# A change to a kernel

A Trainium2 kernel in raw Bass. Each change is traced through the code before it is run; then its result is given, and at the end why.

## The inputs

From the reference program:

~~~python
kernel_name = 'mk_xattn_ffn_d4_seqx_r4_1d71c7'
~~~

The reference program's inputs, by name, type and shape:

~~~text
x: float32 [8, 256, 256]
ctx_1024: float32 [8, 120, 256]
mask_BxS2x1_ff1: float32 [8, 120, 1]
mask_Bx1xSxS2_ik1: int32 [8, 1, 256, 120]
mask_BxS2_bk0: bool [8, 120]
mask_SxS2_bk1: bool [256, 120]
L0_xattn_Wk: float32 [256, 256]
L0_xattn_Wv: float32 [256, 256]
L0_xattn_Wq: float32 [256, 256]
L0_xattn_Wo: float32 [256, 256]
L0_ffn_W_in: float32 [2040, 256]
L0_ffn_b_in: float32 [2040]
L0_ffn_W_out: float32 [256, 2040]
L1_xattn_Wv: float32 [16, 16]
L1_xattn_Wk: float32 [16, 16]
L1_xattn_Wq: float32 [16, 16]
L1_ffn_w1: float32 [1024, 256]
L1_ffn_conv_w: float32 [1024, 1, 3]
L1_ffn_conv_b: float32 [1024]
L1_ffn_w2: float32 [256, 1024]
L2_xattn_wq: float32 [256, 256]
L2_xattn_bq: float32 [256]
L2_xattn_wk: float32 [256, 256]
L2_xattn_bk: float32 [256]
L2_xattn_wv: float32 [256, 256]
L2_xattn_bv: float32 [256]
L2_xattn_wo: float32 [256, 256]
L2_xattn_bo: float32 [256]
L2_ffn_w1_w: float32 [1024, 256]
L2_ffn_w1_s: float32 [1024]
L2_ffn_w2_w: float32 [1024, 256]
L2_ffn_w2_s: float32 [1024]
L2_ffn_h1_w: float32 [1024, 1024]
L2_ffn_h1_s: float32 [1024]
L2_ffn_h2_w: float32 [1024, 1024]
L2_ffn_h2_s: float32 [1024]
L2_ffn_w3_w: float32 [256, 1024]
L2_ffn_w3_s: float32 [256]
L3_xattn_Wqkv: float32 [256, 768]
L3_xattn_bqkv: float32 [768]
L3_xattn_Wo: float32 [256, 256]
L3_xattn_bo: float32 [256]
L3_ffn_Wg: float32 [256, 8]
L3_ffn_bg: float32 [8]
L3_ffn_W1: float32 [8, 256, 256]
L3_ffn_b1: float32 [8, 256]
L3_ffn_W2: float32 [8, 256, 256]
L3_ffn_b2: float32 [8, 256]
~~~

## The kernel

This version passes the check below. Parts that the changes do not touch are left out, as marked.

~~~python
from contextlib import ExitStack
import concourse.bass as bass
from concourse import mybir
F32 = mybir.dt.float32
BF16 = mybir.dt.bfloat16
F32R = mybir.dt.float32r
F16 = mybir.dt.float16
I32 = mybir.dt.int32
U8 = mybir.dt.uint8
ALU = mybir.AluOpType
ACT = mybir.ActivationFunctionType
AX = mybir.AxisListType
ds = bass.ds
B, S, D, SK = 8, 256, 256, 120
NT = B * S // 128
PAIRS = B // 2
TT = NT // PAIRS
TOK = TT * 128
K2 = D // 128
TREES, NODES = 8, 255
INNER, LEAVES = 127, 128
HID = 1024
HT = HID // 128
# ... lines 24 to 33 left out
SEEN = (2 * K2 + 2 * HT + 4) // PAIRS
# ... lines 35 to 48 left out
        self.first, self.last = (3, 10) if heads == 16 else (3, 25)
# ... lines 50 to 61 left out
L1X = Layer("l1x", 2, 1, 16, 1.0 / 16.0)
L2X = Layer("l2x", 4, 2, 16, 0.25)
L3X = Layer("l3x", 6, 3, 32, 8.0 ** -0.5).after(L2X)
LAYERS = (L1X, L2X, L3X)
class Signals:
    pass
def build(nc, a, out, phases=8):
# ... lines 69 to 77 left out
    def put(name, shape, dt, at=None):
        at = cursor if at is None else at
        t = nc.alloc_sbuf_tensor_at(name, shape, dt, offset=at[0])
        at[0] += size(shape, dt)
        assert at[0] <= limit, (name, at[0], limit)
        return t
# ... lines 84 to 87 left out
    m32 = put("m32", [128, TT, SK], I32)
    ident = put("ident", [128, 128], F32)
    identb = put("identb", [128, 128], BF16)
    ones = put("ones", [128, 128], F32)
# ... lines 92 to 98 left out
    veps = put("veps", [128, TT], F32)
    rstd = put("rstd", [128, TT], F32)
    nmean = put("nmean", [128, TT], F32)
    nmr = put("nmr", [128, TT], F32)
    mhalf = put("mhalf", [128, TT], F32)
    ceps = put("ceps", [128, TT], F32)
    tokm = put("tokm", [128, B], F32)
    negb = put("negb", [128, TREES], F32)
# ... lines 107 to 114 stand in the diff
    at = [r1]
    wkvo = put("wkvo", [128, K2, 512], F32, at)
    wqT0 = put("wqT0", [128, K2, D], F32, at)
    winT = put("winT", [128, K2, TREES * NODES], F32, at)
    woutT = put("woutT", [128, 2 * TREES, D], F32, at)
    end1 = at[0]
    at = [r1]
    wq3 = put("wq3", [128, K2, D], F32, at)
# ... lines 123 to 141 left out
    placei = put("placei", [128, NT], I32, at)
# ... lines 143 to 151 left out
    jtab = put("jtab", [1, 2, JOBS], I32, at)
# ... lines 153 to 183 left out
    yT = put("yT", [128, K2, TOK], F32, [at[0] - HT * TOK * 4])
# ... lines 185 to 200 left out
    seen = put("seen", [128, SEEN, HID], F32, at)
    seen_low = put("seen_low", [128, HID], I32, at)
# ... lines 203 to 284 left out
    jtok = put("jtok", [128, NO], I32, at)
    assert at[0] <= r5
    bank = [es.enter_context(nc.psum_tensor(f"bank{b}", [128, 512], F32)) for b in range(8)]
# ... lines 288 to 290 left out
    ld_x, ld_const, ld_l0, ld_in, ld_out_w, ld_l1, ld_l2, ld_h2, ld_l3 = (
        sem(n) for n in ("ld_x", "ld_const", "ld_l0", "ld_in", "ld_out_w", "ld_l1", "ld_l2", "ld_h2", "ld_l3"))
    ld_h1, w_copied = sem("ld_h1"), sem("w_copied")
    ld_x_rest, ld_l3x = sem("ld_x_rest"), sem("ld_l3x")
    ctx_ready, mask_ready = sem("ctx_ready"), sem("mask_ready")
    filled, wvo_ps, wvo_done, wsum, wsum_ps, wrcp, consts, bias_done = (
        sem(n) for n in ("filled", "wvo_ps", "wvo_done", "wsum", "wsum_ps", "wrcp", "consts", "bias_done"))
    ln_var, ln_rstd, xln_ready, xT_ps, xT_ready, res_done = (
        sem(n) for n in ("ln_var", "ln_rstd", "xln_ready", "xT_ps", "xT_ready", "res_done"))
# ... lines 300 to 302 left out
    Bf = Signals()
    Bf.logits, Bf.dec, Bf.act, Bf.cnt, Bf.msk, Bf.out = (
        sem("b_" + n) for n in ("logits", "dec", "act", "cnt", "msk", "out"))
    Ff = Signals()
    Ff.gate, Ff.silu, Ff.h0, Ff.p1, Ff.h1, Ff.p2, Ff.h2, Ff.out = (
        sem("f_" + n) for n in ("gate", "silu", "h0", "p1", "h1", "p2", "h2", "out"))
    Ff.xs, Ff.m0, Ff.g1, Ff.g2, Ff.down, Ff.yT, Ff.low, Ff.lowsum, Ff.long = (
        sem("f_" + n) for n in ("xs", "m0", "g1", "g2", "down", "yT", "low", "lowsum", "long"))
# ... lines 311 to 324 left out
    X = {}
    for L in (L1X, L2X):
# ... lines 327 to 332 left out
        if L is not L1X:
            s.oT, s.oTs, s.out, s.half, s.bo = (sem(L.name + "_" + n) for n in ("oT", "oTs", "out", "half", "bo"))
        X[L.name] = s
    X["l3x"] = X["l2x"]
# ... lines 337 to 344 left out
    LD_SEEN = 16 * SEEN
# ... lines 346 to 356 left out
    def _(sp):
# ... lines 358 to 360 left out
        sp.dma_start(ident[:], a["ident"]).then_inc(ld_const, 16)
# ... lines 362 to 384 left out
        for w, bd in (("bdq", bdq), ("bdk", bdk), ("bdv", bdv)):
            sp.dma_start(bd[:] if bd is not bdk else bd[:].rearrange("p h n -> p (h n)"), a[w]).then_inc(ld_l1, 16)
# ... lines 387 to 399 left out
        for i in range(PAIRS):
            if i >= 1:
                sp.wait_ge(Ff.low, i)
            for q in range(SEEN):
                sp.dma_start(seen[:, q, :], slices[SEEN * i + q]).then_inc(ld_h1, 16)
        for L in LAYERS:
            if phases <= L.phase:
                break
            s = X[L.name]
            if L is L3X:
# ... lines 410 to 414 left out
            sp.wait_ge(res_done, 4 * L.phase + 1)
            sp.wait_ge(wrcp, 1)
            if L is L3X:
                sp.dma_start(wg[:], kp(a["wg"])).then_inc(ld_l3, 16)
                sp.dma_start(bgB[:], a["bg"].partition_broadcast(128)).then_inc(ld_l3, 16)
            elif L is L1X:
# ... lines 421 to 426 left out
            with sp.Fori(0, PAIRS) as i:
                if L is not L3X:
# ... lines 429 to 434 left out
            if L is L2X and phases > 5:
                sp.wait_ge(mask_ready, 16 * 9)
                sp.wait_ge(res_done, 4 * 5 + 1)
                sp.dma_start(h2w[:], kp(w_in["h2T"])).then_inc(ld_h2, 16)
# ... lines 439 to 452 left out
        for j in range(NB):
            job_weights(j, sp.value_load(jtab[0:1, 1, j:j + 1], min_val=0, max_val=NE - 1))
        sp.wait_ge(Hf.sent, 16 * NT)
        for j in range(JOBS):
            if j >= NB:
                sp.wait_ge(Hf.out, j - NB + 1)
                job_weights(j, sp.value_load(jtab[0:1, 1, j:j + 1], min_val=0, max_val=NE - 1))
            job_rows(j, sp.value_load(jtab[0:1, 0, j:j + 1], min_val=0, max_val=NE * PLACES))
        for load, total in ((ld_x, 16), (ld_x_rest, 16), (ld_const, LD_CONST), (ld_l0, LD_L0), (ld_in, LD_IN), (ld_out_w, LD_OUT),
                            (ld_l1, LD_L1), (ld_l2, LD_L2), (mask_ready, (0, 16 * 5, 16 * 9)[sum(phases > q for q in (2, 4))]),
                            (w_copied, W_COPIED), (ld_h1, PAIRS * LD_SEEN + 64), (ld_h2, 16 if phases > 5 else 0),
# ... lines 464 to 473 left out
    def _(pool):
        pool.memset(mhalf[:], -0.5)
        pool.memset(ceps[:], LN_EPS)
        pool.memset(ones[:], 1.0)
        pool.memset(zeros[:], 0.0)
        pool.drain().then_inc(filled, 1)
        pool.sem_inc(res_done, 1)
        def rstd_of(n, shift=False, route=None):
            pool.wait_ge(ln_var, n)
            pool.tensor_tensor(veps[:], mv[:, :, 1], ceps[:], ALU.add)
            if route is not None:
# ... lines 485 to 489 left out
            if shift:
                pool.drain()
                if route is not None:
                    pool.tensor_copy(cells[:, TT * route:TT * route + TT, D + 3], rstd[:])
                last = pool.tensor_tensor(nmr[:], nmean[:], rstd[:], ALU.mult)
            last.then_inc(ln_rstd, 1)
        rstd_of(1)
        def add_bias(p, i):
            pool.wait_ge(xln_ready, 4 * p + i + 1)
# ... lines 499 to 505 stand in the diff
                    pool.tensor_tensor(rows(i), rows(i), boB[:, p // 2 - 2, :].unsqueeze(1).broadcast_to([128, TT, D]),
                                       ALU.add).then_inc(X["l2x"].bo, 1)
                if p == 2:
                    pool.wait_ge(xln_ready, 4 * p + i + 1)
                rstd_of(i + (4 * p + 2), p in (2, 4))
        pool.wait_ge(res_done, 4 * 6 + 1)
        pool.iota(acc[:, 0, :], pattern=[[PLACES // 128, NE]], base=0, channel_multiplier=0,
# ... lines 513 to 552 left out
    def _(dve):
# ... lines 554 to 572 left out
        def residual(i, half, ps):
            xs = x[:, ds(TT * i + 2 * half, 2), :].rearrange("p t d -> p (t d)")
            return dve.tensor_tensor(xs, xs, ps, ALU.add)
        def low_bits(i, q):
            dve.tensor_scalar(seen_low[:], seen[:, q, :].bitcast(I32), 0xFFF, None, ALU.bitwise_and)
            dve.drain()
            dve.tensor_reduce(lowmax[:, ds(i * SEEN + q, 1)], seen_low[:], AX.X, ALU.max)
        def split(hi, lo, v):
            dve.tensor_scalar(high[:].bitcast(I32), v.bitcast(I32), -4096, None, ALU.bitwise_and)
# ... lines 582 to 588 left out
        dve.tensor_copy(identb[:], ident[:])
        dve.tensor_copy(selm[:], ident[:, 0:SK])
# ... lines 591 to 595 left out
        def magnitudes(n, st):
            dve.wait_ge(ld_l1, LD_L1)
            dve.tensor_reduce(stage_sum[:, n:n + 1], st[:], AX.X, ALU.add, apply_absolute_value=True)
# ... lines 599 to 606 left out
            dve.drain()
        def ternary(n, st, q):
            dve.tensor_scalar(st[:], st[:], stage_ws[:, n:n + 1], MAGIC, ALU.mult, ALU.add)
            dve.drain()
            dve.tensor_scalar(st[:], st[:], MAGIC - 1, MAGIC + 1, ALU.max, ALU.min)
            dve.drain()
            dve.tensor_scalar(q[:].rearrange("p k n -> p (k n)"), st[:], MAGIC, None, ALU.subtract)
            if n == 1:
# ... lines 615 to 621 stand in the diff
                    dve.tensor_scalar(pvo[:, j, :], bank[j][0:SK, D:2 * D], tokm[0:SK, ds(i * 2 + j, 1)], None,
                                      ALU.mult).then_inc(A.pvo, 1)
                norm_rows(0, i)
                for j in range(2):
                    dve.wait_ge(A.g, i * 2 + (j + 1))
                    dve.tensor_copy(gS[:, j, :, :].rearrange("p k n -> p (k n)"), bank[j][:, :]).then_inc(A.gS, 1)
                for h in range(2):
                    dve.wait_ge(A.out, i * 2 + (h + 1))
                    residual(i, h, bank[4 + h][:, :])
                dve.drain().then_inc(res_done, 1)
        if phases > 1:
# ... lines 633 to 639 stand in the diff
                        dve.wait_ge(Bf.act, i * (2 * TREES) + (2 * p + c + 1))
# ... lines 641 to 647 stand in the diff
                    dve.tensor_scalar(dec0[0:INNER, p % 2, :], bank[2 + 2 * (p % 2)][0:INNER, :],
                                      negb[0:INNER, p:p + 1], None, ALU.is_gt).then_inc(Bf.dec, 1)
                    if p >= 1:
                        masked(p - 1)
                    if p == 2:
# ... lines 653 to 661 stand in the diff
                    for q in ((), (), (), (0, 1), (), (2, 3), (), (4, 5))[p]:
                        dve.drain()
                        if q == 0:
                            dve.wait_ge(ld_h1, i * LD_SEEN + LD_SEEN)
                        low_bits(i, q)
                dve.drain().then_inc(Ff.low, 1)
                masked(TREES - 1)
                dve.wait_ge(Bf.out, i + 1)
# ... lines 670 to 677 stand in the diff
            dve.drain()
            ln_stats(p, None)
        def logits_down(r):
            n, lg = ROUTES[r][1], (7, 2)[r]
            dve.wait_ge(Hf.lg, (PAIRS - 1, PAIRS)[r])
            dve.tensor_tensor(gl[:, 0:n, :], bank[lg][:, 0:n * NE].rearrange("p (t e) -> p t e", t=n),
                              bgB[:].unsqueeze(1).broadcast_to([128, n, NE]), ALU.add)
            dve.drain()
            dve.tensor_reduce(gmx[:, 0:n], gl[:, 0:n, :], AX.X, ALU.max)
# ... lines 687 to 689 left out
        def expert_choice(r):
# ... lines 691 to 694 left out
            dve.tensor_reduce(gmx[:, 0:n], gex[:, 0:n, :], AX.X, ALU.max)
            dve.tensor_reduce(gsum[:, 0:n], gex[:, 0:n, :], AX.X, ALU.add)
# ... lines 697 to 703 left out
            dve.tensor_reduce(gsum[:, 0:n], gv[:, 0:n, :], AX.X, ALU.max)
# ... lines 705 to 709 left out
            dve.tensor_reduce(ohsum[:], chosen.rearrange("p t e -> p e t"), AX.X, ALU.add)
            dve.drain()
            dve.tensor_tensor(acc[:, r + 1, :], acc[:, r, :], ohsum[:], ALU.add).then_inc(Hf.acc, 1)
        def places(r):
# ... lines 714 to 719 left out
            dve.tensor_reduce(placef[:, c], place[:, c, :], AX.X, ALU.add)
            dve.drain()
            dve.tensor_copy(placei[:, c], placef[:, c]).then_inc(Hf.place, 1)
        def attention(L):
            s, HG, dh, ph, n = X[L.name], L.hg, L.dh, L.phase, L.units
            K, Q = Kpad[L.name], Q2[L.name]
            rm = rm4 if HG == 4 else rm8
            w, hq = dh + 1, L.quarter
            first_mask = 16 * (5 if L is L2X else 1)
            dve.wait_ge(res_done, 4 * ph + 1)
# ... lines 730 to 736 stand in the diff
            for p in range(2):
                for b in range(2):
                    dve.memset(v2(L, b, p)[:, :, 0, dh:dh + 1], 1.0)
            def mask(k):
                dve.drain()
                if k >= 1:
                    dve.wait_ge(s.mt, TT * (L.c0 + k))
                if L is L3X:
# ... lines 745 to 750 left out
                else:
                    dve.wait_ge(mask_ready, first_mask + 16 * k)
                    for h in range(L.sets):
                        if L is L1X:
# ... lines 755 to 758 left out
            def value_rows(k):
                dve.wait_ge(s.vp, L.c0 + k + 1)
                ps = bank[7 if k else 4][0:SK, :].rearrange("p (b n) -> p b n", b=2)
                if L is L1X:
# ... lines 763 to 780 left out
            def low_queries(j, f):
                for g in (2 * f, 2 * f + 1):
# ... lines 783 to 785 left out
                    if L is L1X:
# ... lines 787 to 794 left out
            def maxima(j, m):
# ... lines 796 to 798 left out
                dve.tensor_reduce(MB[:, t, h0 // 8, SK + h0 % 8:SK + h0 % 8 + 4],
                                  b[:, 0:4 * SK].rearrange("p (h k) -> p h k", h=4), AX.X, ALU.max).then_inc(s.red, 1)
# ... lines 801 to 815 left out
            def consume(sg):
# ... lines 817 to 819 left out
                for t in range(2):
                    last = dve.tensor_reduce(pn[:, t, (sg % 2) * hq * w:(sg % 2 + 1) * hq * w]
                                             .rearrange("p (h d) -> p h d", h=hq), acc[:, t], AX.X, ALU.add)
                last.then_inc(s.pvc, 1)
            def normalise(sg):
# ... lines 825 to 828 left out
                if L is not L1X and i >= 1 and sg % 8 == 1:
# ... lines 830 to 835 left out
                if sg % 8 == 7:
                    if L is L1X:
                        dve.drain()
                        xs = x[:, TT * i:TT * i + TT, :]
                        dve.tensor_tensor(xs, xs, o[:], ALU.add).then_inc(res_done, 1)
# ... lines 841 to 848 left out
            def divide(sg):
                i, b, c0 = sg // 8, sg % 8 // 4, (sg % 4) * (D // 4)
                if L is not L1X and i >= 1 and sg % 8 == 0:
# ... lines 852 to 858 left out
                if sg % 8 == 7:
                    done = dve.drain()
                    if L is L1X:
                        xs = x[:, TT * i:TT * i + TT, :]
                        dve.tensor_tensor(xs, xs, o[:], ALU.add).then_inc(res_done, 1)
                    else:
                        done.then_inc(s.o, 1)
            def projected(i, h):
# ... lines 867 to 869 left out
                residual(i, h, bank[7][:, :]).then_inc(s.half if h == 0 else res_done, 1)
            mask(0)
            value_rows(0)
            for step in range(-n, PAIRS * n + L.projected[1] + 1):
                i, u = step // n, step % n
                ahead, after, before = 0 <= i + 1 < PAIRS, 0 <= i + 2 < PAIRS, 0 <= i - 1 < PAIRS
                if 0 <= step - 2 < PAIRS * n:
                    low_part(step - 2)
                sg, rest = (step - 3) // (n // 8) - 1, (step - 3) % (n // 8)
# ... lines 879 to 883 left out
                sl, rest = (step - 4) // (n // 8) - 1, (step - 4) % (n // 8)
# ... lines 885 to 900 left out
                if L is not L1X and before and u in L.projected:
                    projected(i - 1, L.projected.index(u))
                if 1 <= i + 2 <= PAIRS and u == L.stated:
                    dve.wait_ge(ln_rstd, 4 * ph + i + 2)
                    norm_stats(ph, i + 1)
                if L is L3X and i == PAIRS - 1:
# ... lines 907 to 920 left out
        if phases > 2:
            attention(L1X)
# ... lines 923 to 929 left out
        if phases > 3:
            dve.wait_ge(res_done, 4 * 3 + 1)
            dve.wait_ge(xln_ready, 4 * 3 + 1)
            def quantise_rows(i):
                dve.drain()
                dve.tensor_reduce(amax[:], xln[:], AX.X, ALU.max, apply_absolute_value=True)
# ... lines 936 to 944 left out
                for t in range(TT):
                    dve.tensor_scalar(dg[:, 0, t, :], ident[:], sdq[:, 0, t:t + 1], None, ALU.mult)
                dve.drain().then_inc(Df.xq, 1)
            def tap_weights(t):
                for j in range(3):
                    dve.tensor_scalar(taps[:, t, j, :], ident[:], cw[:, t, j:j + 1], None, ALU.mult)
# ... lines 951 to 966 left out
            def quantise_hidden(i):
                dve.wait_ge(Df.mt, i + 1)
                dve.tensor_reduce(amax[:], bank[7][:, :].rearrange("p (t n) -> p t n", t=TT), AX.X, ALU.max)
# ... lines 970 to 972 left out
                for t in range(TT):
                    dve.tensor_scalar(dg[:, 1, t, :], ident[:], qsc[:, 1, t:t + 1], None, ALU.mult)
# ... lines 975 to 982 left out
            def down_residual(i):
                dve.wait_ge(Df.out, i + 1)
                for t in range(TT):
                    xs = x[:, TT * i + t, :]
                    dve.scalar_tensor_tensor(out=xs, in0=bank[4 + t // 2][:, (t % 2) * D:(t % 2) * D + D],
                                             scalar=sdq[:, 1, t:t + 1], in1=xs, op0=ALU.mult, op1=ALU.add)
                dve.drain().then_inc(res_done, 1)
# ... lines 990 to 1010 left out
            for g in range(TILES3 + HT):
                i, t = g // HT, g % HT
                dve.drain()
                if g < TILES3:
                    if i == 0:
                        tap_weights(t)
                    dequantise(g)
                if 2 <= g < TILES3 + 2:
                    largest(g - 2)
                if t == 0 and i < PAIRS:
# ... lines 1021 to 1027 stand in the diff
                if t == 3 and i >= 1:
                    quantise_hidden(i - 1)
                if t >= 4 and i >= 1:
                    scaled_hidden(HT * (i - 1) + 2 * (t - 4))
                    scaled_hidden(HT * (i - 1) + 2 * (t - 4) + 1)
            down_residual(PAIRS - 1)
        if phases > 4:
            dve.wait_ge(ld_l2, LD_L2)
            dve.tensor_scalar(bias2[:, 2:6], bias2[:, 2:6], L2X.scale, None, ALU.mult)
            dve.tensor_scalar(bias2[:, 8:12], bias2[:, 8:12], L3X.scale, None, ALU.mult)
            dve.drain().then_inc(bias_done, 1)
            attention(L2X)
        if phases > 5:
            def split_inputs(n):
                dve.drain()
                dve.wait_ge(xT_ready, n)
                for k in range(K2):
# ... lines 1045 to 1052 stand in the diff
                                             scalar=s12[:, 1, t:t + 1], in1=raw[:, t % 2, :], op0=ALU.mult,
# ... lines 1054 to 1075 stand in the diff
            dve.wait_ge(Hf.cnt, 1)
            dve.tensor_tensor(counts[:], bank[0][0:1, 0:NE], starts[:], ALU.subtract)
            dve.drain()
            dve.tensor_scalar(counts[:], counts[:], 1.0 / 128, 63.5 / 128, ALU.mult, ALU.add)
            dve.drain()
            dve.tensor_scalar(counts[:], counts[:], MAGIC, None, ALU.add)
            dve.drain()
            dve.tensor_scalar(csum[:, 0, NE:], counts[:], MAGIC, None, ALU.subtract)
# ... lines 1084 to 1091 left out
            dve.tensor_reduce(jexp[:], past[:], AX.X, ALU.add)
            dve.drain()
            dve.tensor_reduce(jrowf[:, 0, :], pasts[:], AX.X, ALU.max)
# ... lines 1095 to 1135 left out
    @block.scalar
    def _(act):
        act.dma_start(anc_in[:], a["anc"].rearrange("p (c n) -> p c n", c=2)).then_inc(ld_const, 16)
        act.dma_start(sel_in[:], a["sel"].rearrange("p (h k) -> p h k", h=8)).then_inc(ld_const, 16)
        def evacuate_xT(n, first=6):
            act.wait_ge(xT_ps, n)
            act.activation(xT[:, 0, :], bank[first][:, :], ACT.Copy)
            act.activation(xT[:, 1, :], bank[first + 1][:, :], ACT.Copy)
# ... lines 1144 to 1150 stand in the diff
                                   scale=tokm[0:SK, ds(i * 2 + j, 1)]).then_inc(A.pk, 1)
                for j in range(2):
                    act.wait_ge(A.kvo, i * 2 + (j + 1))
                    act.activation(kvoS[:, j, :, :].rearrange("p k n -> p (k n)"), bank[2 + j][:, :],
                                   ACT.Copy).then_inc(A.kvoS, 1)
                evacuate_xT(i + 2)
# ... lines 1157 to 1163 stand in the diff
                        if c == 0:
                            act.wait_ge(Bf.dec, i * TREES + (p + 1))
                        if p >= 2:
# ... lines 1167 to 1173 stand in the diff
        def exponentials(r):
            n = ROUTES[r][1]
            act.wait_ge(Hf.gl, r + 1)
            act.activation(gex[:, 0:n, :], gl[:, 0:n, :], ACT.Exp).then_inc(Hf.gex, 1)
        def norm_rows(n):
            act.wait_ge(ln_rstd, n)
            act.wait_ge(xT_ps, n - 1)
            for t in range(TT):
# ... lines 1182 to 1184 left out
        def attention(L):
            s, ph, n = X[L.name], L.phase, L.units
            K, Q, M = Kpad[L.name], Q2[L.name], MBT[L.name]
            rm = rm4 if L.hg == 4 else rm8
            if L is not L1X:
                act.wait_ge(bias_done, 1)
            def keys(k):
# ... lines 1192 to 1194 left out
                for g in range(4):
                    ps = bank[(5 if k else 2) + g // 2][:, (g % 2) * 2 * SK:(g % 2) * 2 * SK + 2 * SK]
                    if L is L1X:
# ... lines 1198 to 1202 left out
            def high_queries(j, f):
                act.wait_ge(s.qp, 2 * (L.c0 + j) + f + 1)
                for g in (2 * f, 2 * f + 1):
                    src = slice(64 * (g % 2), 64 * (g % 2) + 64)
                    if L is L1X:
# ... lines 1208 to 1237 left out
            for step in range(-n, PAIRS * n + L.turned[1] + 1):
                i, u = step // n, step % n
                ahead, before = 0 <= i + 1 < PAIRS, 0 <= i - 1 < PAIRS
                if 0 <= step - 1 < PAIRS * n:
                    exponential(step - 1)
                if 0 <= step - 1 < PAIRS * n:
                    high_part(step - 1)
# ... lines 1245 to 1250 left out
                if L is not L1X and before and u in L.turned:
                    output_columns(i - 1, L.turned.index(u))
                if 1 <= i + 2 <= PAIRS and u == L.normed:
                    norm_rows(4 * ph + i + 3)
                if L is L3X and i == PAIRS - 1:
# ... lines 1256 to 1261 left out
                    if u in (15, 20):
                        evacuate_xT(4 * 7 + 2 + (15, 20).index(u), 5)
# ... lines 1264 to 1267 left out
                if 1 <= i + 2 <= PAIRS and u == L.columned:
                    evacuate_xT(4 * ph + i + 3, 5)
        if phases > 2:
            attention(L1X)
        if phases > 3:
# ... lines 1273 to 1306 left out
            for g in range(TILES3 + HT):
# ... lines 1308 to 1315 left out
                if t == 1 and i == PAIRS:
                    act.wait_ge(xT_ps, 4 * 3 + 5)
                    act.activation(xT[:, 0, :], bank[0][:, :], ACT.Copy)
                    act.activation(xT[:, 1, :], bank[1][:, :], ACT.Copy)
                    act.drain().then_inc(xT_ready, PAIRS)
                if t >= 4 and i >= 1:
                    rounded(HT * (i - 1) + 2 * (t - 4))
                    rounded(HT * (i - 1) + 2 * (t - 4) + 1)
# ... lines 1324 to 1330 stand in the diff
                        act.wait_ge(Ff.h0, i * HT + (t - 1))
                    act.activation(raw[:, t % 2, :], bank[2 * (t % 2)][:, :], ACT.Silu,
                                   scale=s12[:, 0, t:t + 1]).then_inc(Ff.silu, 1)
                for t in range(HT):
                    act.wait_ge(Ff.p1, i * HT + (t + 1))
                    if t < 2:
                        act.wait_ge(Ff.h0, i * HT + (HT - 1 + t))
                    else:
# ... lines 1339 to 1341 left out
                evacuate_xT(i + (4 * 5 + 2))
# ... lines 1343 to 1350 left out
                for c in range(K2):
                    act.wait_ge(Ff.down, i * K2 + (c + 1))
                    act.activation(yT[:, c, :], bank[4 + c][:, :], ACT.Copy, scale=s3c[:, c:c + 1]).then_inc(Ff.yT, 1)
# ... lines 1354 to 1369 left out
        if phases > 7:
            norm_rows(4 * 7 + 4)
            cell_rows(PAIRS - 1)
            evacuate_xT(4 * 7 + 4, 5)
# ... lines 1374 to 1380 left out
    def _(pe):
        def transpose_rows(n, first=6):
            pe.wait_ge(xln_ready, n)
            for k in range(K2):
                for t in range(TT):
                    last = pe.transpose(bank[first + k][:, t * 128:t * 128 + 128], xln[:, t, k * 128:k * 128 + 128],
                                        ident[:])
            last.then_inc(xT_ps, 1)
        def tok(t):
            return slice(t * 128, t * 128 + 128)
# ... lines 1391 to 1400 left out
        if phases > 0:
            for i in range(PAIRS):
                pe.wait_ge(res_done, i + 1)
# ... lines 1404 to 1422 left out
                pe.wait_ge(xT_ready, i + 1)
                for j in range(2):
                    pe.wait_ge(A.gS, i * 2 + (j + 1))
                    for q in range(2):
                        for k in range(K2):
                            last = pe.matmul(bank[4 + j][:, q * D:q * D + D], xT[:, k, tok(2 * j + q)],
                                             gS[:, j, k, :], start=(k == 0), stop=(k == K2 - 1))
                    last.then_inc(A.out, 1)
                transpose_rows(i + 2)
        if phases > 1:
# ... lines 1433 to 1442 stand in the diff
                    p = step
                    if p < TREES:
                        if p >= 2:
                            pe.wait_ge(Bf.act, i * (2 * TREES) + (2 * p - 2))
                        for c, n in ((0, INNER), (1, LEAVES)):
                            w0 = NODES * p + INNER * c
                            for k in range(K2):
                                last = pe.matmul(bank[2 + 2 * (p % 2) + c][0:n, :], winT[:, k, w0:w0 + n], xT[:, k, :],
                                                 start=(k == 0), stop=(k == K2 - 1))
                            last.then_inc(Bf.logits, 1)
                    p = step - 1
                    if 0 <= p < TREES:
                        pe.wait_ge(Bf.dec, i * TREES + (p + 1))
                        if p >= 1:
                            pe.wait_ge(Bf.msk, i * (2 * TREES) + 2 * p)
                        for c, n in ((0, INNER), (1, LEAVES)):
# ... lines 1459 to 1465 stand in the diff
                            for t in range(TT):
                                last = pe.matmul(bank[t // 2][:, (t % 2) * D:(t % 2) * D + D],
                                                 msk0[0:n, p % 2, c, tok(t)], woutT[0:n, 2 * p + c, :],
# ... lines 1469 to 1475 stand in the diff
                pe.wait_ge(ld_l3, LD_L3)
                pe.wait_ge(res_done, 4 * 6 + 1 + PAIRS - 1)
            b, c0 = (2, 0) if p == PAIRS - 1 else (7, TT * p)
            for t in range(TT):
                for k in range(K2):
                    last = pe.matmul(bank[b][:, (c0 + t) * NE:(c0 + t + 1) * NE], xT[:, k, tok(t)], wg[:, k, :],
                                     start=(k == 0), stop=(k == K2 - 1))
# ... lines 1483 to 1492 left out
        def attention(L):
            s, HG, dh, ph, w, n = X[L.name], L.hg, L.dh, L.phase, proj[L.name], L.units
            K, Q, M = Kpad[L.name], Q2[L.name], MBT[L.name]
            def keys(k):
                pe.wait_ge(ctx_ready, 16 * (4 * L.order - 3 + k))
                for g in range(4):
                    f = g // 2
                    for c in ((f,) if L is L1X else range(K2)):
                        lhs = bdk[:, g % 2, :] if L is L1X else w[1][:, c, g * 128:g * 128 + 128]
                        last = pe.matmul(bank[(5 if k else 2) + f][:, (g % 2) * 2 * SK:(g % 2) * 2 * SK + 2 * SK], lhs,
                                         ctxp[:, c, :], start=(L is L1X or c == 0), stop=(L is L1X or c == K2 - 1))
                last.then_inc(s.kp, 1)
            def values_in(k):
                if k >= 1:
                    pe.wait_ge(s.mbt, TT * (L.c0 + k))
                for b in range(2):
                    for f in range(K2):
                        ps = bank[7 if k else 4]
                        if L is L1X:
# ... lines 1512 to 1517 left out
            def queries(j, f):
                if f == 0:
                    pe.wait_ge(xT_ready, 4 * ph + j + 1)
                for k in ((f,) if L is L1X else range(K2)):
                    lhs = bdq[:] if L is L1X else w[0][:, k, f * 128:f * 128 + 128]
                    last = pe.matmul(bank[5 + f][:, :], lhs, xT[:, k, :], start=(L is L1X or k == 0),
                                     stop=(L is L1X or k == K2 - 1))
                last.then_inc(s.qp, 1)
            def approximate(j, m):
# ... lines 1527 to 1536 left out
                pe.matmul(ps, Q[j % 2][:, g, tok(t)], K[j % 2][:, 0, r0:r0 + 4, g, b * SK:b * SK + SK],
# ... lines 1538 to 1540 left out
            def transpose_maxima(j, t):
# ... lines 1542 to 1544 left out
                elif L is not L1X and j >= 2:
                    pe.wait_ge(res_done, 4 * ph + j)
# ... lines 1547 to 1594 left out
            def turn_output(i, k):
# ... lines 1596 to 1599 left out
                for t in range(TT):
                    last = pe.transpose(bank[7][:, tok(t)], o[:, t, k * 128:k * 128 + 128], ident[:])
                last.then_inc(s.oT, 1)
            def project(i, h):
                if h == 0:
                    pe.wait_ge(s.oTs, 2 * (L.c0 + i) + 2)
                else:
                    pe.wait_ge(s.half, L.c0 + i + 1)
                for t in range(2):
                    for k in range(K2):
                        last = pe.matmul(bank[7][:, t * D:t * D + D], oT[:, k, tok(2 * h + t)], w[3][:, k, :],
                                         start=(k == 0), stop=(k == K2 - 1))
                last.then_inc(s.out, 1)
# ... lines 1613 to 1619 stand in the diff
                i, u = step // n, step % n
                ahead, before = 0 <= i + 1 < PAIRS, 0 <= i - 1 < PAIRS
                if 0 <= step < PAIRS * n:
                    scores(step)
                if 0 <= step - 3 < PAIRS * n:
                    values(step - 3)
                if ahead and u in (0, 1):
                    queries(i + 1, u)
# ... lines 1628 to 1630 left out
                if L is not L1X and before and u in L.turned:
                    turn_output(i - 1, L.turned.index(u))
                if L is not L1X and before and u in L.projected:
# ... lines 1634 to 1636 left out
                if L is L3X and i == PAIRS - 1:
# ... lines 1638 to 1647 left out
                if 1 <= i + 2 <= PAIRS and u == L.columned:
                    if i + 2 < PAIRS:
                        pe.wait_ge(s.k32, L.c0 + i + 3)
                    transpose_rows(4 * ph + i + 3, 5)
        if phases > 2:
            attention(L1X)
        if phases > 3:
            def dequant_scales(i):
# ... lines 1656 to 1658 left out
                pe.matmul(bank[6][:, :], ones[:], dg[:, 0, :, :].rearrange("p t n -> p (t n)"), start=True,
# ... lines 1660 to 1668 left out
            def up(g):
# ... lines 1670 to 1674 left out
                for k in range(K2):
                    last = pe.matmul(bank[g % 2][:, :], w1q[:, k, tok(t)], xqT[:, i % 2, k, :], start=(k == 0),
# ... lines 1677 to 1687 left out
            def maxima(i):
# ... lines 1689 to 1691 left out
                for t in range(TT):
                    last = pe.transpose(bank[7][:, tok(t)], mrun[:, i % 2, tok(t)], ident[:])
                last.then_inc(Df.mt, 1)
            def hidden_scales(i):
                pe.wait_ge(Df.dgh, i + 1)
                pe.wait_ge(Df.sB, min(i + 3, PAIRS))
                pe.matmul(bank[6][:, :], ones[:], dg[:, 1, :, :].rearrange("p t n -> p (t n)"), start=True,
                          stop=True).then_inc(Df.qb, 1)
            def down(i):
                if i >= 1:
                    pe.wait_ge(res_done, 4 * 3 + 1 + i)
                for t in range(TT):
                    for k in range(HT):
                        if t == 0:
                            pe.wait_ge(Df.hq, i * HT + (k + 1))
                        last = pe.matmul(bank[4 + t // 2][:, (t % 2) * D:(t % 2) * D + D], hq[:, k, tok(t)],
                                         w2q[:, k, :], start=(k == 0), stop=(k == HT - 1))
                last.then_inc(Df.out, 1)
            pe.wait_ge(res_done, 4 * 3 + 1)
            pe.wait_ge(xT_ready, 4 * 3 + 1)
            dequant_scales(0)
            quantised_columns(0)
            for g in range(TILES3 + HT):
                i, t = g // HT, g % HT
                if g < TILES3:
# ... lines 1717 to 1723 stand in the diff
                    pe.wait_ge(Df.deq, TILES3)
                    for k in range(K2):
                        for q in range(TT):
                            last = pe.transpose(bank[k][:, tok(q)], xln[:, q, k * 128:k * 128 + 128], ident[:])
                    last.then_inc(xT_ps, PAIRS)
                if t == 3 and i >= 1:
                    maxima(i - 1)
                if t == 3 and i < PAIRS - 1:
# ... lines 1732 to 1740 left out
        def parts(ps, w, hi, lo, short, start, stop):
            if short:
                w, hi, lo = w.bitcast(F32R), hi.bitcast(F32R), lo.bitcast(F32R)
            pe.matmul(ps, w, hi, start=start, stop=False)
            return pe.matmul(ps, w, lo, start=False, stop=stop)
        def gates_and_first(i, short):
            for t in range(HT):
                if t >= 2:
                    pe.wait_ge(Ff.m0, i * HT + (t - 1))
                for n, wt in enumerate((f1, f2)):
                    for k in range(K2):
# ... lines 1752 to 1757 stand in the diff
                    pe.wait_ge(Ff.m0, i * HT + HT)
                if t >= 4:
                    pe.wait_ge(Ff.g1, i * HT + (t - 3))
                for k in range(HT):
                    if t == 0:
                        pe.wait_ge(Ff.h0, i * HT + (k + 1))
                    last = parts(bank[[4, 5, 0, 1][t % 4]][:, :], h1w[:, k, tok(t)], hah[:, k, :], hal[k][:],
                                 short, k == 0, k == HT - 1)
                last.then_inc(Ff.p1, 1)
        def second(i, short):
            for t in range(HT):
                if t >= 4:
                    pe.wait_ge(Ff.g2, i * HT + (t - 3))
                if t == 2:
                    pe.wait_ge(Ff.g1, i * HT + HT)
                for k in range(HT):
                    if t == 0:
                        pe.wait_ge(Ff.h1, i * HT + (k + 1))
                    last = parts(bank[[2, 3, 0, 1][t % 4]][:, :], h2w[:, k, tok(t)], hb[:, k, :], hbl[:, k, :],
                                 short, k == 0, k == HT - 1)
                last.then_inc(Ff.p2, 1)
            for k in range(HT):
                for c in range(K2):
                    if c == 0:
                        pe.wait_ge(Ff.h2, i * HT + (k + 1))
                    last = parts(bank[4 + c][:, :], f3[:, k, c * 128:c * 128 + 128], hah[:, k, :], hal[k][:],
                                 short, k == 0, k == HT - 1)
                    if k == HT - 1:
                        last.then_inc(Ff.down, 1)
# ... lines 1787 to 1816 stand in the diff
        def job_transposes(j):
            pe.wait_ge(Hf.norm, j + 1)
            if j >= 2:
                pe.wait_ge(Hf.xT, j - 1)
            for k in range(K2):
                last = pe.transpose(bank[4 + j % 2][:, tok(k)], jxln[:, j % NB, k * 128:k * 128 + 128], ident[:])
            last.then_inc(Hf.xt, 1)
        def job_up(j):
# ... lines 1825 to 1827 left out
            for f in range(K2):
                for k in range(K2):
                    last = pe.matmul(bank[j % 2][:, tok(f)], jw[:, j % NB, W1 + k * D + f * 128:W1 + k * D + f * 128 + 128], jxT[:, j % 3, k, :],
# ... lines 1831 to 1855 left out
def constants():
# ... lines 1857 to 1876 left out
    return {"ident": np.eye(128, dtype=np.float32), "anc": anc.reshape(128, -1), "sel": sel.reshape(128, -1),
            "tgt": tgt, "rm4": rm4, "rm8": rm8,
            "rev": np.broadcast_to(np.arange(NE, 0, -1, dtype=np.float32), (128, NE)).copy()}
def layout(v):
# ... lines 1881 to 1893 left out
    b_in = f["L0_ffn_b_in"].reshape(TREES, NODES)
    bin2 = np.zeros((128, TREES, 2), b_in.dtype)
# ... lines 1896 to 1937 left out
~~~

## The check

Each version is built for the chip and then run in the instruction-level simulator with its race detector on. The run must end, and the outputs must be finite and agree with the reference within bounds. A version can fail by a data race, a semaphore race, a deadlock, NaN or inf, wrong values, a read of memory that it has not written, or a refusal by the build. The simulator fills memory that was never written with NaN and refuses most reads of bytes that still belong to an earlier tile. The race detector takes semaphore waits and drains, with what follows from them, as order. Queue order serves between TensorE's matmuls and transposes, except in the row-tile case below; on another engine it does not order a compute instruction's write after an earlier compute instruction's read, whatever the distance. It also counts as data races, when nothing orders them, two engines on one PSUM bank and 32-partition quadrant, reads included; two matmuls from different row tiles of one tiling mode into one bank and quadrant; and two Pool instructions in which different Q7 cores both read or both write the same 16 partitions, the cores being counted from each operand's start partition. A wait on an engine's compute instruction covers its earlier compute instructions. Most reads of SBUF or PSUM bytes last written under another tensor's name are refused, padding included.

## Change 1, to the kernel above

~~~diff
--- before.py
+++ after.py
@@ -107,8 +107,8 @@
     bin2 = put("bin2", [128, TREES, 2], F32)
     tgt = put("tgt", [128, 2], F32)
     lowmax = put("lowmax", [128, SEEN * PAIRS], F32)
-    lowall = put("lowall", [128, 2], F32)
-    longw = put("longw", [128, 2], I32)
+    lowall = put("lowall", [128, 1], F32)
+    longw = put("longw", [128, 1], I32)
     anc = put("anc", [128, 2, 128], BF16)
     zeros = put("zeros", [128, CELL], F32)
     r1 = cursor[0]
@@ -499,7 +499,7 @@
             pool.tensor_tensor(rows(i), rows(i), boB[:, p // 2 - 2, :].unsqueeze(1).broadcast_to([128, TT, D]),
                                ALU.add).then_inc(X["l2x"].bo, 1)
         for p in range(6):
-            with pool.Fori(0, PAIRS) as i:
+            for i in range(PAIRS):
                 if p == 4:
                     pool.wait_ge(ld_l2, LD_L2)
                     pool.wait_ge(xln_ready, 4 * p + i + 1)
@@ -615,7 +615,7 @@
                 dve.drain().then_inc(wrcp, 1)
         if phases > 0:
             dve.wait_ge(ld_x_rest, 16)
-            with dve.Fori(0, PAIRS) as i:
+            for i in range(PAIRS):
                 norm_stats(0, i)
                 for j in range(2):
                     dve.wait_ge(A.pk, i * 2 + (j + 1))
@@ -633,7 +633,7 @@
             dve.wait_ge(ld_in, LD_IN)
             dve.tensor_scalar(negb[0:INNER, :], bin2[0:INNER, :, 0], -1.0, None, ALU.mult)
             dve.drain()
-            with dve.Fori(0, PAIRS) as i:
+            for i in range(PAIRS):
                 def masked(p):
                     dve.wait_ge(Bf.cnt, i * TREES + (p + 1))
                     for c, n in ((0, INNER), (1, LEAVES)):
@@ -641,7 +641,7 @@
                         dve.scalar_tensor_tensor(out=msk0[0:n, p % 2, c, :], in0=bank[6 + c][0:n, :],
                                                  scalar=tgt[0:n, c:c + 1], in1=act0[0:n, p % 2, c, :],
                                                  op0=ALU.is_equal, op1=ALU.mult).then_inc(Bf.msk, 1)
-                with dve.If(i == 2):
+                if i == 2:
                     weight_scales()
                 for p in range(TREES):
                     dve.wait_ge(Bf.logits, i * (2 * TREES) + (2 * p + 1))
@@ -653,9 +653,9 @@
                         norm_stats(1, i)
                     if p in (4, 6):
                         n, st, q = ((0, stage_w1, w1q), (1, stage_w2, w2q))[p // 2 - 2]
-                        with dve.If(i == 1):
+                        if i == 1:
                             magnitudes(n, st)
-                        with dve.If(i == 2 + n):
+                        if i == 2 + n:
                             ternary(n, st, q)
                     if p == 3:
                         norm_rows(1, i)
@@ -670,8 +670,7 @@
                 for h in range(2):
                     residual(i, h, bank[h][:, :])
                 dve.drain().then_inc(res_done, 1)
-            dve.tensor_reduce(lowall[:, 0:1], lowmax[:, 0:2 * K2 + HT], AX.X, ALU.max)
-            dve.tensor_reduce(lowall[:, 1:2], lowmax[:, 2 * K2 + HT:SEEN * PAIRS], AX.X, ALU.max)
+            dve.tensor_reduce(lowall[:], lowmax[:], AX.X, ALU.max)
             dve.drain().then_inc(Ff.low, 1)
         def route_stats(p):
             dve.wait_ge(ln_rstd, 4 * 7 + p)
@@ -730,7 +729,7 @@
             if L is L2X:
                 dve.wait_ge(ld_l2, LD_L2)
                 dve.wait_ge(Ff.lowsum, 1)
-                dve.tensor_copy(longw[:], bank[7][:, 0:2]).then_inc(Ff.long, 1)
+                dve.tensor_copy(longw[:], bank[7][:, 0:1]).then_inc(Ff.long, 1)
             for p in range(2):
                 dve.memset(V2[p][:], 0.0)
             dve.drain()
@@ -1021,7 +1020,7 @@
                     next_stats(i)
                 if t == 1 and i < PAIRS:
                     next_rows(i)
-                if t == 1 and i >= 2:
+                if t == 2 and i >= 2:
                     down_residual(i - 2)
                 if t == 2 and i < PAIRS - 1:
                     quantise_rows(i + 1)
@@ -1045,8 +1044,13 @@
                     if k:
                         dve.drain()
                     split(xhi[:, k, :], xlo[:, k, :], xT[:, k, :]).then_inc(Ff.xs, 1)
+            def down_residual(i):
+                for h in range(2):
+                    dve.wait_ge(Ff.out, i * 2 + (h + 1))
+                    residual(i, h, bank[6 + h][:, :])
+                dve.drain().then_inc(res_done, 1)
             split_inputs(4 * 5 + 1)
-            with dve.Fori(0, PAIRS) as i:
+            for i in range(PAIRS):
                 for t in range(HT):
                     dve.wait_ge(Ff.silu, i * HT + (t + 1))
                     dve.scalar_tensor_tensor(out=raw[:, t % 2, :], in0=bank[2 * (t % 2) + 1][:, :],
@@ -1054,22 +1058,21 @@
                                              op1=ALU.mult).then_inc(Ff.m0, 1)
                     dve.drain()
                     split(hah[:, t, :], hal[t][:], raw[:, t % 2, :]).then_inc(Ff.h0, 1)
+                    if t == 2 and i >= 1:
+                        down_residual(i - 1)
                 norm_stats(5, i)
                 norm_rows(5, i)
                 for t in range(HT):
                     dve.drain()
                     dve.wait_ge(Ff.g1, i * HT + (t + 1))
                     split(hb[:, t, :], hbl[:, t, :], raw[:, t % 2, :]).then_inc(Ff.h1, 1)
-                with dve.If(i < PAIRS - 1):
+                if i < PAIRS - 1:
                     split_inputs(i + (4 * 5 + 2))
                 for t in range(HT):
                     dve.drain()
                     dve.wait_ge(Ff.g2, i * HT + (t + 1))
                     split(hah[:, t, :], hal[t][:], raw[:, t % 2, :]).then_inc(Ff.h2, 1)
-                for h in range(2):
-                    dve.wait_ge(Ff.out, i * 2 + (h + 1))
-                    residual(i, h, bank[6 + h][:, :])
-                dve.drain().then_inc(res_done, 1)
+            down_residual(PAIRS - 1)
         if phases > 6:
             attention(L3X)
         def job_table():
@@ -1144,7 +1147,7 @@
             act.drain().then_inc(xT_ready, 1)
         evacuate_xT(1)
         if phases > 0:
-            with act.Fori(0, PAIRS) as i:
+            for i in range(PAIRS):
                 for j in range(2):
                     act.wait_ge(A.kv, i * 2 + (j + 1))
                     act.activation(pk[:, j, :], bank[j][0:SK, 0:D], ACT.Silu,
@@ -1157,7 +1160,7 @@
         for w, copy in w_in.items():
             act.dma_start(copy, a[w]).then_inc(w_copied, 16)
         if phases > 1:
-            with act.Fori(0, PAIRS) as i:
+            for i in range(PAIRS):
                 for p in range(TREES):
                     for c, n in ((0, INNER), (1, LEAVES)):
                         act.wait_ge(Bf.logits, i * (2 * TREES) + (2 * p + c + 1))
@@ -1167,7 +1170,7 @@
                             act.wait_ge(Bf.msk, i * (2 * TREES) + (2 * p - 2))
                         act.activation(act0[0:n, p % 2, c, :], bank[2 + 2 * (p % 2) + c][0:n, :], ACT.Silu,
                                        bias=bin2[0:n, p, c:c + 1]).then_inc(Bf.act, 1)
-                evacuate_xT(i + (4 * 1 + 2))
+                evacuate_xT(i + (4 * 1 + 2), 2)
         def cell_rows(i):
             act.wait_ge(res_done, 4 * 6 + 1 + i + 1)
             act.activation(cells[:, TT * i:TT * i + TT, 0:D], x[:, TT * i:TT * i + TT, :], ACT.Copy).then_inc(Hf.cells, 1)
@@ -1324,7 +1327,7 @@
         if phases > 4:
             attention(L2X)
         if phases > 5:
-            with act.Fori(0, PAIRS) as i:
+            for i in range(PAIRS):
                 for t in range(HT):
                     act.wait_ge(Ff.gate, i * HT + (t + 1))
                     if t >= 2:
@@ -1433,10 +1436,11 @@
             pe.wait_ge(consts, 1)
             pe.wait_ge(ld_in, LD_IN)
             pe.wait_ge(ld_out_w, LD_OUT)
-            with pe.Fori(0, PAIRS) as i:
-                pe.wait_ge(res_done, i + (4 + 1))
+            for i in range(PAIRS):
+                if i == 0:
+                    pe.wait_ge(res_done, 4 + 1)
                 pe.wait_ge(xT_ready, i + (4 + 1))
-                with pe.If(i == 2):
+                if i == 2:
                     pe.wait_ge(wsum, 1)
                     pe.matmul(bank[6][:, 0:2], ones[:], stage_sum[:], start=True, stop=True).then_inc(wsum_ps, 1)
                 for step in range(TREES + 2):
@@ -1459,7 +1463,12 @@
                             last = pe.matmul(bank[6 + c][0:n, :], anc[0:INNER, c, 0:n], dec0[0:INNER, p % 2, :],
                                              start=True, stop=True)
                         last.then_inc(Bf.cnt, 1)
+                    if step == TREES:
+                        pe.wait_ge(Bf.act, i * (2 * TREES) + (2 * TREES - 2))
+                        transpose_rows(i + (4 + 2), 2)
                     p = step - 2
+                    if p == 0 and i >= 1:
+                        pe.wait_ge(res_done, i + (4 + 1))
                     if 0 <= p < TREES:
                         for c, n in ((0, INNER), (1, LEAVES)):
                             pe.wait_ge(Bf.msk, i * (2 * TREES) + (2 * p + c + 1))
@@ -1469,7 +1478,6 @@
                                                  start=(p == 0 and c == 0 and t % 2 == 0),
                                                  stop=(p == TREES - 1 and c == 1), skip_group_check=True)
                 last.then_inc(Bf.out, 1)
-                transpose_rows(i + (4 + 2))
         def gate_logits(p):
             pe.wait_ge(xT_ready, 4 * 7 + p + 1)
             if p == 0:
@@ -1613,7 +1621,9 @@
             pe.wait_ge(res_done, 4 * ph + 1)
             if L is L2X:
                 pe.wait_ge(Ff.low, PAIRS + 1)
-                pe.matmul(bank[7][:, 0:2], ones[:], lowall[:], start=True, stop=True).then_inc(Ff.lowsum, 1)
+                pe.matmul(bank[7][:, 0:1], ones[:], lowall[:], start=True, stop=True).then_inc(Ff.lowsum, 1)
+            if L is L1X:
+                pe.wait_ge(xT_ready, 4 * ph + 1)
             keys(0)
             values_in(0)
             for step in range(-n, PAIRS * n + L.projected[1] + 1):
@@ -1717,7 +1727,7 @@
                     up(g)
                 if 1 <= g <= TILES3:
                     conv(g - 1)
-                if t == 0 and i >= 2:
+                if t == 1 and i >= 2:
                     down(i - 2)
                 if g == TILES3:
                     pe.wait_ge(xln_ready, 4 * 3 + 5)
@@ -1752,6 +1762,8 @@
                         last = parts(bank[2 * (t % 2) + n][:, :], wt[:, k, tok(t)], xhi[:, k, :], xlo[:, k, :],
                                      short, k == 0, k == K2 - 1)
                 last.then_inc(Ff.gate, 1)
+                if t == 1 and i >= 1:
+                    turn_down(i - 1)
             pe.wait_ge(res_done, i + (4 * 5 + 1))
             for t in range(HT):
                 if t == 2:
@@ -1787,30 +1799,28 @@
         if phases > 5:
             pe.wait_ge(ld_h1, PAIRS * LD_SEEN + 64)
             pe.wait_ge(Ff.long, 1)
-            long12 = pe.value_load(longw[0:1, 0:1])
-            long2 = pe.value_load(longw[0:1, 1:2])
-            with pe.Fori(0, PAIRS) as i:
-                pe.wait_ge(Ff.xs, i * K2 + K2)
-                with pe.If(long12 == 0):
-                    gates_and_first(i, True)
-                with pe.If(long12 != 0):
-                    gates_and_first(i, False)
-                transpose_rows(i + (4 * 5 + 2))
-                pe.wait_ge(ld_h2, 16)
-                with pe.If(long2 == 0):
-                    second(i, True)
-                with pe.If(long2 != 0):
-                    second(i, False)
-                pe.wait_ge(xT_ready, i + (4 * 5 + 2))
-                pe.wait_ge(Ff.yT, i * K2 + 1)
-                for c in range(K2):
-                    if c == 1:
-                        pe.wait_ge(Ff.yT, i * K2 + 2)
-                    for t in range(TT):
-                        last = pe.transpose(bank[6 + t // 2][:, (t % 2) * D + c * 128:(t % 2) * D + c * 128 + 128],
-                                            yT[:, c, tok(t)], ident[:])
-                        if c == 1 and t % 2:
-                            last.then_inc(Ff.out, 1)
+            long = pe.value_load(longw[0:1, 0:1])
+            def turn_down(i):
+                pe.wait_ge(xT_ready, 4 * 5 + 2 + i)
+                pe.wait_ge(Ff.yT, (i + 1) * K2)
+                for h in range(2):
+                    for t in (2 * h, 2 * h + 1):
+                        for c in range(K2):
+                            last = pe.transpose(bank[6 + h][:, (t % 2) * D + c * 128:(t % 2) * D + c * 128 + 128],
+                                                yT[:, c, tok(t)], ident[:])
+                    last.then_inc(Ff.out, 1)
+            def all_pairs(short):
+                for i in range(PAIRS):
+                    pe.wait_ge(Ff.xs, i * K2 + K2)
+                    gates_and_first(i, short)
+                    transpose_rows(i + (4 * 5 + 2))
+                    pe.wait_ge(ld_h2, 16)
+                    second(i, short)
+                turn_down(PAIRS - 1)
+            with pe.If(long != 0):
+                all_pairs(False)
+            with pe.If(long == 0):
+                all_pairs(True)
         if phases > 6:
             pe.wait_ge(ld_l3x, LD_L3X)
             attention(L3X)
~~~

### Trace

1. Hunks in order.
- `lowall` and `longw` shrink from `[128, 2]` to `[128, 1]`.
- Pool, DVE, ACT and PE loops over pairs are unrolled in Python, and `If(i == ..)` becomes a Python `if`.
- One `tensor_reduce` covers all of `lowmax`; the `lowsum` matmul and the `longw` copy use one column of bank 7.
- Phase 3: PE `down(i - 2)` moves from t 0 to t 1, and DVE `down_residual(i - 2)` from t 1 to t 2.
- FFN (phase 5): the DVE residual of pair i-1 moves to t 2 of pair i. The PE transposes become `turn_down`, called after gate t 1 of the next pair. One flag `long` picks one whole-loop branch.
- Phase 1: `transpose_rows(i + 6, 2)` at step 8 into banks 2 and 3, evacuated by ACT from bank 2. The `res_done` wait moves to step 2 for i >= 1.
- L1X: PE gains `xT_ready >= 9`.

2. Flags. SEEN = (4 + 16 + 4) / 4 = 6, so `lowmax` has 24 columns. `low_bits(i, q)` writes column 6i+q for q 0..5 and i 0..3, which is all 24. The reduce comes after the drain carrying `res_done`. The matmul has a `[128, 1]` fp32 moving operand into `bank[7][:, 0:1]`, and the copy converts one fp32 column to I32 in SBUF. The only printed register load is `longw[0:1, 0:1]`. PE still waits for `Ff.low` 5, and the value load for `Ff.long` 1. The offsets do not shift, since each size is rounded up to 32 bytes.

3. Unrolled names. `ds(i * 2 + j, 1)` and plain slices take integers. `masked` is redefined in each trip and used in it. `if i == 2 + n` fires at i = 2 (n = 0) and i = 3 (n = 1), after `weight_scales()` at i = 2. The second `def down_residual` on DVE rebinds the name, but the last phase 3 call, `down_residual(PAIRS - 1)`, has already run by then in build order.

4. Phase 1, are banks 2 and 3 free at step 8? Trees alternate: p = 6 uses 2 and 3, p = 7 uses 4 and 5. ACT's reads of p = 6 are covered by `Bf.act` i*16 + 14. DVE's dec read of bank 2 for p = 6 is covered by `Bf.dec` i*8 + 8, waited in the same step for p = 7. `xln_ready` i+6 comes from `norm_rows(1, i)` at DVE p = 3, long before.

5. Does ACT overwrite `xT` while logits read it? The last logits (p = 7) are issued at step 7, and `evacuate_xT` waits for `xT_ps`, incremented by a later PE transpose. The Trainium skill's TensorE page states that matmuls complete in program order, so that wait covers them.

6. Next pair start. PE no longer waits for `res_done` there.
- Pair 1 waits `xT_ready` 6. That closes banks 2 and 3 (evacuated) and ACT's p = 7 reads of 4 and 5, since ACT evacuates afterwards. DVE's p = 7 dec read was covered by `Bf.dec`.
- Banks 6 and 7: the count for p = 0 comes after PE's own earlier `Bf.msk` wait for p = 7, so DVE's `masked(7)` is done.
- Banks 0 and 1: pair 1 writes them first at step 2, after `res_done >= 6`, which pair 0's residual produces. For pair 3 it is 8. Pair 0 keeps its wait for 5.
- At i = 2 the `wsum` matmul writes bank 6 with the last reader already waited for. `weight_scales` reads it before DVE's pair 2 `Bf.dec`, which PE awaits before the next count write.

7. Could `act0`, `dec0` or `msk0` be overwritten early, now that PE runs ahead? ACT's first write of pair i+1 waits `Bf.dec` (i+1)*8 + 1, issued after DVE finished pair i, `masked(7)` included. DVE itself waits `Bf.out` at the end of a pair, so PE's `msk0` and `dec0` reads are over. No cycle: the step 2 wait needs only pair i-1's residual, whose `Bf.out` PE has already issued.

8. Entry to L1X. The last transpose is n = 9, into banks 2 and 3, and `keys(0)` writes banks 2 and 3. The added `xT_ready >= 9` is met by `evacuate_xT(9, 2)`, so the ACT reads end first; bank 4 is also free, ACT's p = 7 being earlier in that queue.

9. Phase 3. At i = 2: PE t 1 issues `down(0)` after `up(17)`; DVE t 2 waits `Df.out` 1. Of PE's work at g = 17, DVE's `dequantise(17)` needs only that earlier `up`. `sdq[:, 1]` and the hidden scales are next renewed by `quantise_hidden(i - 1)` at t 3, after t 2. At i = 4, t 1 follows the g = 32 transposes into banks 0 and 1, while `down` uses 4 and 5. Some bodies are left out, but the printed move only delays both ends together.

10. FFN, first trips. Pair 0: gates, no `turn_down`; `res_done` 21 holds; `transpose_rows(22)` to banks 6 and 7. Pair 1: gates t 0, t 1, then `turn_down(0)` waits `xT_ready` 22 and `Ff.yT` 2. ACT evacuates 22 and writes `yT` without needing pair 1. Each bank gets its four transposes before `Ff.out`, in the same columns as before. DVE at pair 1 t 2 waits `Ff.out` 1 then 2, and adds; `res_done` becomes 22. PE, after its gate loop, waits `res_done` 1 + 21 = 22. Gates t 2 to 7 need `m0` up to 6; DVE reaches those after its residual, so no cycle. The later `transpose_rows(23)` into banks 6 and 7 therefore follows the residual reads.

11. Removed end-of-pair waits, what leaned on them?
- Gates of pair 1 write banks 0 to 3: `second` ended with `Ff.h2` all eight, and those follow ACT's g2 reads.
- Banks 4 and 5: p1 of pair 1 comes after `turn_down(0)`'s `Ff.yT` wait.
- `hah` and `hal` rewritten at h0 of pair 1: DVE waits `Ff.silu`, from `Ff.gate` of pair 1, which follows pair 0's final PE reads.
- `raw` slots 0 and 1: ACT waits `Ff.gate` of pair 1, after PE's `Ff.h2` 8.
- `yT` rewritten by ACT in pair 1 waits `Ff.down`, from a PE instruction after the transposes.

12. `yT` is placed at `at[0] - HT * TOK * 4`, over the first 4096 bytes of a 16384-byte stretch whose name is in the left-out lines. If that is `hb` or `hbl`, DVE rewrites it only after `Ff.g1`, hence after p1, hence after `turn_down`. If it were `hah`, h0 of the next pair would clobber it. The printed lines do not name it, and they show no conflict.

13. Last trip. `turn_down(3)` waits `xT_ready` 25 and `Ff.yT` 8; DVE's final `down_residual(3)` brings `res_done` to 25, the count phase 6 waits for. `norm_stats(5, 3)` prepares the next phase's first rows, whose residual was added in pair 1. Both branches of `long` make the same increments, and exactly one runs.

14. Weighing: no printed order is missing. The riskiest new access is the late read of `yT` together with banks 6 and 7; the latter is closed by `pe.wait_ge(res_done, i + (4 * 5 + 1))`, and the former rests on the unseen aliased tensor. The forecast is a pass.

Verdict before the run: it passes the check (chance of passing: 77 in 100).

### Result

The version passed the check. It also gave the right result on a Trainium2 chip.

## Why change 1 passed

A near version failed with a data race:

~~~text
PsumBankConflict: PSUM bank conflict (core 0): PE WRITE(bank2) and the earlier Activation READ(bank2) both use PSUM bank 2, partitions 0-31, and nothing orders them: the earlier instruction is Activation instruction #104 and engine PE is only synchronized with Activation instructions through #103.
Prior Instruction I-6273 : ACT Activation wait:S[xT_ps]>=9 out=[dt.float32@xT_51_set:[[1024, 128], [1, 512]]] in=[dt.float32@bank2_set:[[512, 128], [1, 512]], 0, 1, 0] func=ActivationFunctionType.Copy 
[cut]
~~~

From that version to this one:

~~~diff
--- before.py
+++ after.py
@@ -1623,4 +1623,6 @@
                 pe.wait_ge(Ff.low, PAIRS + 1)
                 pe.matmul(bank[7][:, 0:1], ones[:], lowall[:], start=True, stop=True).then_inc(Ff.lowsum, 1)
+            if L is L1X:
+                pe.wait_ge(xT_ready, 4 * ph + 1)
             keys(0)
             values_in(0)
~~~

The easiest place to break is the entry to L1X. The change sends the phase 1 transposes to banks 2 and 3 with `transpose_rows(i + (4 + 2), 2)`, and ACT evacuates them with `evacuate_xT(i + (4 * 1 + 2), 2)`. For i = 3 that is n = 9. `keys(0)` then writes `bank[2]` and `bank[3]`.

PE's earlier `pe.wait_ge(res_done, 4 * ph + 1)` is 9 here, met by DVE's residual. That follows `Bf.out` and does not cover ACT's evacuation. In `queries(0, 0)`, `xT_ready` 9 is awaited only after `keys(0)`.

The added `pe.wait_ge(xT_ready, 4 * ph + 1)` closes it. `act.drain().then_inc(xT_ready, 1)` comes after both copies.

The near version lacks just that wait. Its message names the ACT copy that waits `S[xT_ps]>=9` and reads bank2, with PE synchronized only through Activation #103 while the read is #104. The PE instruction is cut, so the `keys(0)` matmul is likely.

The message gives the rule as applied: PE and ACT on one bank, partitions 0-31, with nothing ordering them. The Trainium skill's PSUM page calls two engines on one bank and quadrant at once a collision. Previously the transposes used the default banks 6 and 7.

The trace in hindsight. The forecast was right. Step 8 decided it: last transpose n = 9, banks 2 and 3, `keys(0)` on the same banks, and the added `xT_ready >= 9`. The near run confirms that risk.

Step 2 has one false sentence: "The only printed register load is `longw[0:1, 0:1]`". The code also prints `sp.value_load(jtab[0:1, 1, j:j + 1]` and `sp.value_load(jtab[0:1, 0, j:j + 1]`; it is the only load of `longw`.

Step 10 is also wrong that DVE reaches all the `m0` counts "after its residual". `down_residual(i - 1)` follows the `m0` and `h0` of t 2, so the pair's first three `m0` increments come before it and only those from t 3 on come after. There is still no cycle, since `turn_down(i - 1)` is issued before gate t 2.

Step 12 left open which tensor lies under `yT`. The pass settles that no fault reaches the check there, though the tensor's name stays unprinted. Steps 6 and 9 also lean on left-out bodies, `weight_scales` and the phase 3 helpers.

To carry over. When a transpose and its evacuation move to other PSUM banks, find the next PE writer of those banks, across the phase boundary too, and check that what it waits for covers the evacuation: the evacuating engine's own semaphore, or another engine's increment that follows a wait for it, not merely any increment of another engine.
